# A change to a kernel

A Trainium2 kernel in raw Bass. Each change is traced through the code before it is run; then its result is given, and at the end why.

## The inputs

From the reference program:

~~~python
kernel_name = 'mk_sandwich_d1_jaxref_r8_e312d3'
~~~

The reference program's inputs, by name, type and shape:

~~~text
L0_attn_x: float32 [16, 256, 128]
L0_attn_W_qkv: float32 [128, 384]
L0_attn_b_qkv: float32 [384]
L0_attn_W_out: float32 [128, 128]
L0_attn_b_out: float32 [128]
L0_ffn_Wfc_s: float32 [128, 512]
L0_ffn_bfc_s: float32 [512]
L0_ffn_Wproj_s: float32 [512, 128]
L0_ffn_bproj_s: float32 [128]
L0_ffn_Wr: float32 [128, 8]
L0_ffn_Wfc: float32 [8, 128, 512]
L0_ffn_bfc: float32 [8, 512]
L0_ffn_Wproj: float32 [8, 512, 128]
L0_ffn_bproj: float32 [8, 128]
~~~

## The kernel

This version passes the check below. Parts that the changes do not touch are left out, as marked.

~~~python
import struct
from contextlib import ExitStack
import concourse.bass as bass
from concourse import mybir
ALU = mybir.AluOpType
ACT = mybir.ActivationFunctionType
F32 = mybir.dt.float32
BF16 = mybir.dt.bfloat16
F32R = mybir.dt.float32r
I32 = mybir.dt.int32
U32 = mybir.dt.uint32
AX_X = mybir.AxisListType.X
P = 128
D = 128
H, E = 16, 8
L = 256
TILES = 4
STEP = TILES * P
HID = 512
CH = HID // P
NE = 8
BLK = 256
FEAT_EPS = 1e-4
# ... lines 24 to 26 left out
def bf16_parts(value):
    parts = []
    for _ in range(3):
        bits = struct.unpack("<I", struct.pack("<f", value))[0] & 0xFFFF0000
        parts.append(struct.unpack("<f", struct.pack("<I", bits))[0])
        value -= parts[-1]
    return parts
def sandwich_kernel(nc, x, w_qkv, b_qkv, w_out, b_out, wfc_s, bfc_s, wproj_s, bproj_s, wr, wfc, bfc, wproj,
# ... lines 35 to 38 left out
    NS = TOKENS // STEP
# ... lines 40 to 44 left out
    EARLY = -(-(2 * STEP * COUNTED - NE * (BLK - 1)) // BLK)
    LIST = TOKENS + BLK
    ROW = D + 1
    WROW = HID + CH * D + CH + D
    B1_AT = HID + CH * D
    B2_AT = B1_AT + CH
# ... lines 51 to 58 left out
    with ExitStack() as ctx:
        def sb(name, shape, dt=F32):
            return ctx.enter_context(nc.sbuf_tensor(name, shape, dt))
        def bank(name, shape, dt=F32):
            return ctx.enter_context(nc.psum_tensor(name, shape, dt))
        def sem(name):
            return ctx.enter_context(nc.semaphore(name))
        ident = sb("ident", [P, P])
        ones3 = sb("ones3", [P, P], BF16)
        head_ones = sb("head_ones", [P, H])
        before = sb("before", [P, P], BF16)
        ones_bf = sb("ones_bf", [P, P], BF16)
        iota8 = sb("iota8", [P, NE])
        list_base = sb("list_base", [P, NE])
        dest = sb("dest", [P, NS, 2, TILES], I32)
        neg_half = sb("neg_half", [P, NT // 2])
        ln_eps = sb("ln_eps", [P, TILES])
        minus_one = sb("minus_one", [P, TILES])
# ... lines 77 to 82 stand in the diff
        taken = [0]
        def early(*shape):
            size = 1
            for n in shape:
                size *= n
            part = shared[:, taken[0]:taken[0] + size]
            taken[0] += size
            if len(shape) == 2:
                return part.rearrange("p (a b) -> p a b", a=shape[0])
            if len(shape) == 3:
                return part.rearrange("p (a b c) -> p a b c", a=shape[0], b=shape[1])
            return part
# ... lines 95 to 101 left out
        w2s_sb = sb("w2s_sb", [P, CH, D])
        NBIAS = NE * CH + CH
# ... lines 104 to 109 left out
        bk_col, bv_col = bkv_col[:, 0:1], bkv_col[:, 1:2]
# ... lines 111 to 113 left out
        b12 = sb("b12", [P, NE, CH + D])
# ... lines 115 to 135 left out
        xn_t = early(STEP)
        e_qk = early(2, STEP)
        r_qk = early(2, STEP)
        q0 = early(STEP)
        KV = sb("KV", [P, E, STEP])
        vr = sb("vr", [P, E, STEP])
        KC = early(STEP)
        pden = early(STEP)
        rden = sb("rden", [P, TILES, H])
        rden8 = early(TILES, E, H)
        qn = early(STEP)
        Z = sb("Z", [P, E, STEP])
# ... lines 148 to 150 left out
        xt2 = sb("xt2", [P, STEP])
        hs = sb("hs", [P, CH, STEP])
# ... lines 153 to 199 left out
        bT = bank("bT", [P, STEP])
        bA = bank("bA", [P, STEP])
        bB = bank("bB", [P, STEP])
        bV = [bank(f"bV{n}", [P, STEP]) for n in range(2)]
        bO = bank("bO", [P, STEP])
        bS = bank("bS", [P, STEP])
        bH = bank("bH", [P, STEP])
        bK = bV[0]
        ps_den, ps_keep = bB[:, 0:TILES * H], bS[:].bitcast(BF16)
        def ps_lg(i):
            return (bS if isinstance(i, int) and i >= NS else bB)[:, 64:64 + TILES * NE]
        def ps_rank(i):
            return (bS if isinstance(i, int) and i >= NS else bH)[:, 128:128 + TILES * NE]
        blk_t = [bT[:, 0:BLK], bH[:, 0:BLK]]
        blk_h = [[bV[0], bV[1]], [bA, bB]]
        blk_y = [bO, bS]
        half_bank = [blk_y[(NB - 2) % 2], blk_y[(NB - 1) % 2]]
        def y_bank(b, m):
# ... lines 218 to 223 stand in the diff
            consts setup_pe setup_dve setup_act ln0_late k_first k_eps
            ln0_mv ln0_st ve0_ready pow0_done ln0_rstd xn_first keep_ready xn_ready t0_done xnt_ready q_mm k_mm v_mm q_read k_read v_ready qk_ready
            kv_prod kc_ready kv_sum p_ready den_done den_inv rden_ready exp_done qn_ready z0_ready z_ready z1_ready out_done
            ln1_st ln1_mv ve1_ready ve2_ready pow1_done pow2_done ln1_rstd attn_ready x1_ready sq_done ln2_rstd
            xn2_ready rows_ready t2_done xt2_ready
            fc_done w1s_hi w1s_lo xt2_rest xt2_lo gelu_done sh_done sh_read
            lg_done lg_read top_ready idx_ready hot_ready hot_both chosen_ready rank_done pair_red acc_red acc_ready
            place_ready placed_ready pos_ready scattered scattered_late
            pads_ready spare_in cnt_done cnt_read tab table_ready ends_ready tails_in
            blk_tp blk_xhi blk_whi blk_wlo blk_tr blk_fc blk_gelu blk_mm2 blk_yr
            half_mm2 half_yr diag_ready
            gate_exp gate_w fin_zero fin_sh fin_sum fin_st fin_mv fin_ve fin_pow fin_shift fin_n fin_done out_stored""".split()
# ... lines 236 to 270 left out
        def from_on(b, first):
            return not isinstance(b, int) or b >= first
        def store(sp, g):
            sp.wait_ge(s["fin_done"], g + 1)
            sp.dma_start(out_rows[g * STEP:(g + 1) * STEP, :].rearrange("(t p) d -> p t d", p=P),
                         SH[:, TILES * g:TILES * (g + 1)]).then_inc(s["out_stored"], 16)
        @block.sync
        def _(sp):
# ... lines 279 to 281 left out
            n = NE * CH
            sp.dma_start(bias_rows[0:n, :], bfc.rearrange("e (c p) -> (e c) p", p=P)).then_inc(s["bias_in"], 16)
            sp.dma_start(bias_rows[n:n + CH, :], bfc_s.rearrange("(c p) -> c p", p=P)).then_inc(s["bias_in"], 16)
            sp.dma_start(X[:, TILES:2 * TILES, :], xt(TILES, 2 * TILES)).then_inc(s["x_second"], 16)
            sp.wait_ge(s["consts"], 1)
            for k, src in enumerate((b_out, bproj_s)):
                sp.dma_start(bias_raw[0:96:32, k],
                             src.rearrange("(o d) -> o d", o=1).broadcast_to([3, D])).then_inc(s["rows_in"], 16)
# ... lines 290 to 294 left out
            def rotate(st):
                sp.wait_ge(s["v_ready"], st + 1)
                for d in range(1, E):
                    m = d * H
                    sp.dma_start(vr[0:P - m, d], vr[m:P, 0]).then_inc(vr_in[d // 2], 16)
                    sp.dma_start(vr[P - m:P, d], vr[0:m, 0]).then_inc(vr_in[d // 2], 16)
            def pack(e):
                sp.dma_start(packed[e, :, 0:HID], wfc[e]).then_inc(s["packed_w"], 16)
                sp.dma_start(packed[e, :, HID:B1_AT].rearrange("p (c n) -> p c n", c=CH),
                             wproj[e].rearrange("(c p) n -> p c n", p=P)).then_inc(s["packed_w"], 16)
            rotate(0)
            sp.dma_start(b12[:, :, CH:CH + D], bproj.rearrange("(o e) d -> o e d", o=1).broadcast_to([P, NE, D])
# ... lines 307 to 335 left out
            def load_block(b, n, turn):
# ... lines 337 to 341 left out
                if from_on(b, NBUF):
# ... lines 343 to 357 left out
            for g in range(SPLIT):
                for j in range(TILES):
                    at = 2 * (g * STEP + j * P)
# ... lines 361 to 363 left out
            for g in range(SPLIT, NS):
                sp.dma_start(Y[g // PER_Y][:, g % PER_Y].rearrange("p t k d -> p t (k d)"),
                             results[2 * g * STEP:2 * (g + 1) * STEP, :]
# ... lines 367 to 375 left out
        @block.gpsimd
        def _(pool):
            g = nc.gpsimd
            g.memset(bias_raw[:], 0.0).then_inc(s["consts"], 1)
            g.memset(bias3[:], 0.0)
            g.memset(ones3[:], 0.0)
            g.memset(ident[:], 0.0)
            g.memset(before[:], 1.0)
            g.memset(ones_bf[:], 1.0)
            g.memset(keep[:], 1.0)
            g.memset(neg_half[:], -0.5)
            g.memset(ln_eps[:], LN_EPS)
# ... lines 388 to 393 stand in the diff
            g.memset(one8[:], 1.0).then_inc(s["consts"], 1)
            pool.wait_ge(s["consts"], 2)
            g.affine_select(out=ident[:], in_=ident[:], compare_op=ALU.not_equal, fill=1.0, base=0,
                            pattern=[[-1, P]], channel_multiplier=1)
            g.memset(keep[:].rearrange("p (s l) -> p s l", l=L)[:, :, 0:1], 0.0)
            g.affine_select(out=before[:], in_=before[:], compare_op=ALU.is_gt, fill=0.0, base=0,
                            pattern=[[1, P]], channel_multiplier=-1).then_inc(s["consts"], 1)
            def root0(a, b, count):
                g.tensor_tensor(rstd0[:, a:b], ve0[:, a:b], neg_half[:, 0:b - a], ALU.pow
                                ).then_inc(s["pow0_done"], 1)
                pool.wait_ge(s["pow0_done"], count)
                g.tensor_tensor(shift0[:, a:b], neg_mean0[:, a:b], rstd0[:, a:b], ALU.mult
# ... lines 406 to 457 left out
            g.iota(dest[:], [[2 * STEP, NS], [1, 2], [2 * P, TILES]], base=0, channel_multiplier=2)
            g.iota(steps16[:], [[0, NE], [BLK, LIST // BLK - 1]], base=0, channel_multiplier=0,
                   allow_small_or_imprecise_dtypes=True)
            g.iota(bnum[:], [[1, NB], [0, NE]], base=0, channel_multiplier=0, allow_small_or_imprecise_dtypes=True)
            g.iota(b256[:], [[BLK, NB]], base=0, channel_multiplier=0,
                   allow_small_or_imprecise_dtypes=True).then_inc(s["consts"], 1)
            pool.wait_ge(s["rows_in"], 32)
            parts = [0]
            def bias_part_done(ins):
                parts[0] += 1
                ins.then_inc(s["bias_parts"], 1)
                pool.wait_ge(s["bias_parts"], parts[0])
            bias_part_done(g.tensor_copy(bias_f, bias_raw[:]))
            for n in range(3):
# ... lines 472 to 477 stand in the diff
                    bias_part_done(g.tensor_tensor(bias_f, bias_f, bias_part[n][:], ALU.subtract))
            def fill_pads():
                for k in range(0, PADS, 3):
                    ins = g.memset(pads[:, k:k + 3], 0.0)
                ins.then_inc(s["pads_ready"], 1)
                pool.wait_ge(s["pads_ready"], 1)
                g.iota(pads[:].bitcast(I32)[:, :, :, D:ROW], [[BLK, PADS], [P, 2], [0, 1]], base=PAIRS,
                       channel_multiplier=1).then_inc(s["pads_ready"], 1)
            def scatters(i, first, last):
                if first == 0:
                    pool.wait_ge(s["pos_ready"], i - 1)
# ... lines 489 to 500 left out
            def route_chosen(i):
                pool.wait_ge(s["hot_ready"], i - 1)
                if from_on(i, 3):
# ... lines 504 to 511 left out
            def route_placed(i):
                pool.wait_ge(s["place_ready"], i - 1)
                if from_on(i, 3):
                    pool.wait_ge(s["pos_ready"], i - 2)
                g.tensor_tensor(placed[:], onehot[:], place[:].unsqueeze(1).broadcast_to([P, 2, TILES, NE]),
# ... lines 517 to 520 left out
            def iteration(i, head, tail, nxt, routed):
                if tail:
# ... lines 523 to 527 left out
                if nxt and routed:
                    route_gaps(i)
                    route_chosen(i)
                if tail:
# ... lines 532 to 535 left out
                if nxt and routed:
# ... lines 537 to 539 left out
                if tail and not nxt:
                    inv_std2(i)
                if nxt:
                    pool.wait_ge(s["kv_sum"], 4 * i + 1)
                    pool.wait_ge(s["qn_ready"], i + 1)
                    if from_on(i, 1):
# ... lines 546 to 548 left out
                if nxt and routed:
                    route_placed(i)
                if tail and nxt:
# ... lines 552 to 554 left out
                if routed:
# ... lines 556 to 586 left out
        def _(act):
# ... lines 588 to 594 left out
            a.activation(neg_ident[:], ident[:], ACT.Copy, scale=-1.0)
            def normal(which, dst, src, ready, count, total=None):
                act.wait_ge(s[f"ln{which}_rstd"], count)
                alone(act)
                for j in range(TILES):
                    ins = a.activation(dst(j), src(j), ACT.Identity, bias=shift[:, which, j:j + 1],
                                       scale=rstd[:, which, j:j + 1],
                                       accum_out=None if total is None else total[:, j:j + 1])
# ... lines 603 to 606 left out
            def ln0_apply(st):
                act.wait_ge(s["ln0_rstd"], 3 if from_on(st, 4) else 2)
                act.wait_ge(s["t0_done"], st)
                alone(act)
                for j in range(TILES):
                    ins = a.activation(xn[:, j], Xt(st, j), ACT.Identity, bias=col(shift0, st, j),
                                       scale=col(rstd0, st, j))
                ins.then_inc(s["xn_ready"], 1)
            def ln0_first():
                act.wait_ge(s["ln0_rstd"], 1)
                for j in range(TILES):
                    a.activation(xn[:, j], Xt(0, j), ACT.Identity, bias=col(shift0, 0, j),
                                 scale=col(rstd0, 0, j)).then_inc(s["xn_first"], 1)
            def late_sums():
                act.wait_ge(x_in[1], 16)
                for j in range(NT // 2, NT):
                    ins = a.activation(SH[:, j], X[:, j], ACT.Identity,
                                       accum_out=sum0[:, j - NT // 2:j - NT // 2 + 1])
                ins.then_inc(s["ln0_late"], 1)
            def late_squares():
                act.wait_ge(s["ln0_late"], 2)
                for j in range(NT // 2, NT):
                    ins = a.activation(SH[:, j], X[:, j], ACT.Square, bias=neg_mean0[:, j:j + 1],
                                       accum_out=sq0[:, j - NT // 2:j - NT // 2 + 1])
                ins.then_inc(s["ln0_late"], 1)
            def squares_of_x1(i):
                act.wait_ge(s["x1_ready"], i)
                alone(act)
                for j in range(TILES):
                    ins = a.activation(attn[:, j], Xt(i - 1, j), ACT.Square, scale=float(D),
                                       bias=neg_sum2[:, j:j + 1], accum_out=sq2[:, j:j + 1])
                ins.then_inc(s["sq_done"], 1)
            def rows_to_project(st, again):
                act.wait_ge(s["t0_done"], st + 1)
                if again:
                    act.wait_ge(s["v_mm"], st)
                a.activation(xn_t[:], bT[:], ACT.Copy).then_inc(s["xnt_ready"], 1)
            def qk_maps(st, again):
                act.wait_ge(s["q_mm"], st + 1)
                if again:
                    act.wait_ge(s["qk_ready"], 2 * st)
# ... lines 648 to 653 stand in the diff
            def v_rows(st, again):
# ... lines 655 to 664 stand in the diff
                a.activation(e_qk[:, 0], bA[:], ACT.Exp, bias=bq_scaled[:], scale=E ** -0.5)
                a.activation(r_qk[:, 0], bA[:], ACT.Relu, bias=bq_scaled[:],
                             scale=E ** -0.5).then_inc(s["q_read"], 1)
                v_rows(0, False)
                act.wait_ge(s["k_mm"], 1)
                a.activation(e_qk[:, 1], bB[:], ACT.Exp, bias=bk_col).then_inc(s["k_first"], 1)
                a.activation(r_qk[:, 1], bB[:], ACT.Relu, bias=bk_col).then_inc(s["k_read"], 1)
            def setup_weights():
                act.wait_ge(s["setup_pe"], 3)
                for half, bank in enumerate((bO, bV[1])):
                    ins = a.activation(wout_rot[:, 4 * half:4 * half + 4],
                                       bank[:].rearrange("p (a d) -> p a d", a=4), ACT.Copy)
                ins.then_inc(s["setup_act"], 1)
                act.wait_ge(s["w_rest"], 48)
                a.activation(w1s_hi[:], w1s_sb[:], ACT.Copy).then_inc(s["w1s_hi"], 1)
            act.wait_ge(s["w_first"], 32)
            for m in range(3):
                ins = a.activation(wqkv_sb[:, m], wqkv_raw[:, m * D:(m + 1) * D].rearrange("p (h e) -> p e h", h=H),
                                   ACT.Copy)
            ins.then_inc(s["setup_act"], 1)
# ... lines 685 to 688 left out
            def gelus(st, first, last, banks=(bH,) * CH):
                for c in range(first, last):
                    act.wait_ge(s["fc_done"], CH * st + c + 1)
                    a.activation(hs[:, c], banks[c][:], ACT.Gelu_apprx_tanh,
                                 bias=bias_cols[:, NE * CH + c:NE * CH + c + 1]).then_inc(s["gelu_done"], 1)
            def shared_out(st):
                act.wait_ge(s["sh_done"], st + 1)
                a.activation(SH[:, bass.ds(TILES * st, TILES), :], bA[:].rearrange("p (t d) -> p t d", t=TILES),
                             ACT.Copy).then_inc(s["sh_read"], 1)
            def rows_of(i):
                act.wait_ge(s["xn2_ready"], i - 1)
                if from_on(i, 3) and not second_set(i):
                    act.wait_ge(s["scattered"], 16 * 2 * TILES * (min(i - 2, COUNTED) if isinstance(i, int) else i - 2))
                rows = rows_of_step[second_set(i)]
                for k in range(2):
                    a.activation(rows[:, k, :, 0:D], xn2[:], ACT.Copy)
                dst = dest[:, i - 2] if isinstance(i, int) else \
                    dest[:, bass.ds(i - 2, 1)].rearrange("p o k t -> p (o k) t")
                a.activation(rows[:].bitcast(I32)[:, :, :, D:ROW].rearrange("p k t o -> p k (t o)"), dst, ACT.Copy
                             ).then_inc(s["rows_ready"], 1)
            def rest_of_x(i):
                if from_on(i, 3):
                    act.wait_ge(s["fc_done"], CH * (i - 2))
                act.wait_ge(s["xt2_rest"], i - 1)
                a.activation(xt2_lo[:], bT[:], ACT.Copy).then_inc(s["xt2_lo"], 1)
            def attention_out(i):
                if from_on(i, 2):
                    act.wait_ge(s["sq_done"], i - 1)
                normal(1, lambda j: attn[:, j], lambda j: bO[:, j * D:(j + 1) * D], "attn_ready", i, attn_sum)
            def second_norm(i):
                if from_on(i, 2):
                    act.wait_ge(s["t2_done"], i - 1)
                    act.wait_ge(s["rows_ready"], i - 1)
                normal(2, lambda j: xn2[:, j], lambda j: Xt(i - 1, j), "xn2_ready", i)
            def second_input(i, bank=bT):
                act.wait_ge(s["t2_done"], i)
                a.activation(xt2[:], bank[:], ACT.Copy).then_inc(s["xt2_ready"], 1)
            def iteration(i, head, tail, nxt, routed):
                if not head:
                    rest_of_x(i)
                    rows_of(i)
                    gelus(i - 2, 0, CH, spread_h)
# ... lines 731 to 746 stand in the diff
                if from_on(i, 1):
                    act.wait_ge(s["exp_done"], i)
                a.activation(rden8[:], rden[:].unsqueeze(2).broadcast_to([P, TILES, E, H]), ACT.Copy
                             ).then_inc(s["rden_ready"], 1)
# ... lines 751 to 757 stand in the diff
                    squares_of_x1(i)
                if isinstance(i, int) and i == 0:
                    setup_weights()
                if routed:
                    shared_out(i - 2)
# ... lines 763 to 770 stand in the diff
                    second_norm(i)
                    act.wait_ge(s["t2_done"], i)
                    if from_on(i, 2):
                        act.wait_ge(s["fc_done"], CH * (i - 1))
                    a.activation(xt2_hi[:], bT[:], ACT.Copy)
                    second_input(i)
            all_iterations(act, iteration)
            def step(b, n, turn):
                at = b if isinstance(b, int) else -1
                if at == 0:
                    attention_out(NS)
                if not isinstance(b, int) or b < NB:
                    act.wait_ge(wb_in[n], 16 * turn(0) + 16)
                    if from_on(b, 2):
                        act.wait_ge(s["blk_fc"], b - 1)
                    a.activation(w_hi[n % 2][:], wb[n][:, 0:HID], ACT.Copy).then_inc(s["blk_whi"], 1)
# ... lines 787 to 791 left out
                if from_on(b, 1):
                    m = (n - 1) % NBUF
                    act.wait_ge(s["blk_fc"], b)
                    if from_on(b, 3):
                        act.wait_ge(s["blk_mm2"], b - 2)
                    for c in range(CH):
                        ins = a.activation(hb[m % 2][:, c],
                                           blk_h[m % 2][c // 2][:, (c % 2) * BLK:(c % 2 + 1) * BLK],
                                           ACT.Gelu_apprx_tanh, bias=wb[m][:, B1_AT + c:B1_AT + c + 1])
# ... lines 801 to 810 left out
            def shared_in(g):
                act.wait_ge(s["fin_zero"], CLEAR_ORDER.index(g) + 1)
                a.activation(fin_bank[g][:], SH[:, TILES * g:TILES * (g + 1)].rearrange("p t d -> p (t d)"),
                             ACT.Copy).then_inc(s["fin_sh"], 1)
            for c in range(CH):
                gelus(NS - 1, c, c + 1, late_h)
                shared_in(CLEAR_ORDER[c])
            for g in CLEAR_ORDER[CH:]:
                shared_in(g)
            for n in range(NS):
                m = n % 3
                act.wait_ge(s["fin_shift"], n + 1)
                for j in range(TILES):
                    ins = a.activation(SH[:, TILES * n + j], fin_bank[n][:, j * D:(j + 1) * D], ACT.Identity,
                                       bias=shift[:, m, j:j + 1], scale=rstd[:, m, j:j + 1])
# ... lines 826 to 828 left out
        def _(pe):
            t = nc.tensor
            def warm_up(n, bank=bH):
                for _ in range(n):
                    t.matmul(bank[:].rearrange("p (t d) -> p t d", t=TILES), zeros[:],
                             zeros[:].unsqueeze(1).broadcast_to([P, TILES, D]), start=True, stop=True)
            pe.wait_ge(s["consts"], 2)
            warm_up(6)
            pe.wait_ge(s["consts"], 3)
            pe.wait_ge(s["bias_in"], 48)
            pe.wait_ge(s["setup_dve"], 1)
            t.transpose(bS[:, 0:NBIAS], bias_rows[:], ident[0:NBIAS, 0:NBIAS])
            t.transpose(bS[:, 64:67], bqkv_rows[:].rearrange("r e h -> r (e h)"), ident[0:3, 0:3]
                        ).then_inc(s["setup_pe"], 1)
            pe.wait_ge(s["w_first"], 32)
            t.transpose(bO[:, 0:D], wout_sb[:], ident[:]).then_inc(s["setup_pe"], 1)
            warm_up(3)
            def transposes(src, done, bank=bT):
                for j in range(TILES):
                    ins = t.matmul(bank[:, j * P:(j + 1) * P], src[:, j], ident[:], start=(j == 0), stop=True,
                                   is_transpose=True, skip_group_check=True)
                ins.then_inc(s[done], 1)
            def add_bias(bank, which):
                t.matmul(bank[:].rearrange("p (t d) -> p t d", t=TILES), ones3[:],
                         bias3[:, which].unsqueeze(1).broadcast_to([P, TILES, D]), start=True, stop=False,
                         skip_group_check=True)
            def ln0_transposes(st):
                pe.wait_ge(s["xn_ready"], st)
                if from_on(st, 3):
                    pe.wait_ge(s["xt2_lo"], st - 2)
                transposes(xn, "t0_done")
            def project(st, again):
                pe.wait_ge(s["xnt_ready"], st + 1)
                if from_on(st, 3):
                    pe.wait_ge(s["sh_read"], st - 2)
                t.matmul(bA[:], w3[:, 0:D], xn_t[:], start=True, stop=True).then_inc(s["q_mm"], 1)
                if not again:
                    t.matmul(bH[:], w3[:, 2 * D:3 * D], xn_t[:], start=True, stop=True).then_inc(s["v_mm"], 1)
                if again:
# ... lines 868 to 875 stand in the diff
                ins = t.matmul(bT[:, j * P:(j + 1) * P], xn[:, j], ident[:], start=(j == 0), stop=True,
                               is_transpose=True, skip_group_check=True)
            ins.then_inc(s["t0_done"], 1)
            pe.wait_ge(s["setup_act"], 1)
            project(0, False)
            pe.wait_ge(s["setup_dve"], 3)
            w2t = wout_t[:].rearrange("p a e h -> p (a e h)")
            for d in range(E):
# ... lines 884 to 893 stand in the diff
                t.matmul(bank[:], lo, xt2_hi[:], start=False, stop=True).then_inc(s["fc_done"], 1)
            def proj(st, c):
                pe.wait_ge(s["gelu_done"], CH * st + c + 1)
                for j in range(TILES):
                    ins = t.matmul(bA[:, j * D:(j + 1) * D], hs[:, c, j * P:(j + 1) * P], w2s_sb[:, c],
# ... lines 899 to 905 stand in the diff
            def out_part(st, part):
                if part:
                    pe.wait_ge(s["z_ready"], 3 * st + part)
                else:
                    pe.wait_ge(s["z0_ready"], st + 1)
                if part == 1 and not (isinstance(st, int) and st == NS - 1):
                    pe.wait_ge(s["z1_ready"], st + 1)
                for d in ((0,), (1, 2, 3), (4, 5), (6, 7))[part]:
                    for j in range(TILES):
                        ins = t.matmul(bO[:, j * D:(j + 1) * D], Z[:, d, j * P:(j + 1) * P], wout_rot[:, d],
                                       start=False, stop=True, skip_group_check=True)
                if part == 3:
                    ins.then_inc(s["out_done"], 1)
            def logits(i):
                if isinstance(i, int) and i == NS:
                    pe.wait_ge(s["kv_sum"], 4 * NS)
                elif isinstance(i, int) and i > NS:
                    pe.wait_ge(s["acc_ready"], i - 2)
                else:
                    pe.wait_ge(s["k_read"], i + 1)
                for j in range(TILES):
                    ins = t.matmul(ps_lg(i)[:, j * NE:(j + 1) * NE], xt2[:, j * P:(j + 1) * P], wr_sb[:],
                                   start=True, stop=True)
                ins.then_inc(s["lg_done"], 1)
            def ranks(i):
                pe.wait_ge(s["chosen_ready"], i - 1)
                rk = ps_rank(i).rearrange("p (t e) -> p t e", t=TILES)
                t.matmul(ps_rank(i), before[:], chosen[:].rearrange("p t e -> p (t e)"), start=True,
                         stop=False, skip_group_check=True)
                for j in range(TILES - 1):
                    n = TILES - 1 - j
                    t.matmul(rk[:, j + 1:, :], ones_bf[:],
                             chosen[:, j, :].unsqueeze(1).broadcast_to([P, n, NE]), start=False, stop=False,
                             skip_group_check=True)
                t.matmul(rk, ones_bf[:], chosen_acc[:].unsqueeze(1).broadcast_to([P, TILES, NE]), start=False,
                         stop=True, skip_group_check=True).then_inc(s["rank_done"], 1)
            def rest_of_x(i):
                pe.wait_ge(s["xt2_ready"], i)
                t.matmul(bT[:], neg_ident[:], xt2_hi[:], start=False, stop=True, skip_group_check=True
                         ).then_inc(s["xt2_rest"], 1)
            def iteration(i, head, tail, nxt, routed):
                again = from_on(i, 1)
                ga = from_on(i, 3)
                if isinstance(i, int) and i == 2:
                    pe.wait_ge(s["w1s_lo"], 1)
                if not head:
                    pe.wait_ge(s["xt2_ready"], i - 1)
                    logits(i)
                    proj_bias(i - 2)
                    pe.wait_ge(s["xt2_lo"], i - 1)
                    pe.wait_ge(s["kv_prod"], E // 2 * NS)
                    pe.wait_ge(s["qn_ready"], NS)
                    pe.wait_ge(s["place_ready"], i - 2)
                    pe.wait_ge(s["cnt_read"], 1)
                    for c in range(CH):
                        fc(i - 2, c, True, spread_h[c])
                    ranks(i)
                    for c in range(CH):
                        proj(i - 2, c)
# ... lines 965 to 977 stand in the diff
                    pe.wait_ge(s["p_ready"], i + 1)
                    if routed:
                        pe.wait_ge(s["lg_read"], i - 1)
                    t.matmul(ps_den, ones3[:], eps3[:].broadcast_to([P, TILES * H]), start=True, stop=False,
                             skip_group_check=True)
                    for j in range(TILES):
                        ins = t.matmul(ps_den[:, j * H:(j + 1) * H], pden[:, j * P:(j + 1) * P], head_ones[:],
# ... lines 985 to 995 stand in the diff
                        ins = t.transpose(bB[:, j * P:(j + 1) * P],
                                          rden8[:, j].rearrange("p e h -> p (e h)"), ident[:])
                    ins.then_inc(s["exp_done"], 1)
                if nxt:
# ... lines 1000 to 1006 stand in the diff
                    pe.wait_ge(s["attn_ready"], i)
                else:
# ... lines 1009 to 1014 stand in the diff
                    t.matmul(bB[:, 0:NE], ones_bf[:], chosen_acc[:], start=True, stop=True
                             ).then_inc(s["cnt_done"], 1)
                out_part(i, 0)
# ... lines 1018 to 1034 stand in the diff
                t.matmul(bS[:, 0:NE], ones_bf[:], chosen_acc[:], start=True, stop=False, skip_group_check=True)
                for j in range(TILES):
                    ins = t.matmul(bS[:, 0:NE], ones_bf[:], chosen[:, j, :], start=False, stop=True,
                                   skip_group_check=True)
                ins.then_inc(s["cnt_done"], 1)
            def rows_turned(b, n, turn):
                pe.wait_ge(xb_in[n], 16 * turn(0) + 16)
                if from_on(b, 2):
                    pe.wait_ge(s["blk_tr"], b - 1)
                for c in range(2):
                    ins = t.transpose(blk_t[n % 2][:, c * P:(c + 1) * P], xb[n][:, c, 0:D], ident[:])
                ins.then_inc(s["blk_tp"], 1)
            def first_layer(b, n, turn):
# ... lines 1048 to 1050 left out
                if from_on(b, 3):
# ... lines 1052 to 1055 left out
                for c in range(CH):
# ... lines 1057 to 1062 left out
            def second_layer(b, n):
                m = (n - 2) % NBUF
                pe.wait_ge(s["blk_gelu"], b - 1)
                if from_on(b, 4):
# ... lines 1067 to 1074 left out
                for r in range(2):
# ... lines 1076 to 1080 left out
                    for c in range(CH):
                        ins = t.matmul(bank_y[:, r * D:(r + 1) * D], hb[m % 2][:, c, r * P:(r + 1) * P],
                                       wb[m][:, HID + c * D:HID + (c + 1) * D],
                                       start=(c == 0 and (halves or r == 0)), stop=True, skip_group_check=True)
# ... lines 1085 to 1087 left out
            def step(b, n, turn):
# ... lines 1089 to 1099 left out
                if from_on(b, 1) and (not isinstance(b, int) or b - 1 < NB):
                    first_layer(b, n, turn)
                if at == 3:
                    pe.wait_ge(s["xt2_ready"], NS)
                    logits(NS + 1)
                if at == 4:
                    ranks(NS + 1)
                    total()
                if from_on(b, 2):
                    second_layer(b, n)
            over_blocks(pe, step, extra=2)
            def cleared(g):
                t.matmul(fin_bank[g][:].rearrange("p (t d) -> p t d", t=TILES), zeros[:],
                         zeros[:].unsqueeze(1).broadcast_to([P, TILES, D]), start=True, stop=False,
                         skip_group_check=True).then_inc(s["fin_zero"], 1)
            def routed_in(g):
# ... lines 1116 to 1119 left out
                for j in range(TILES):
                    if g < SPLIT:
                        pe.wait_ge(y_part[TILES * g + j], 16)
                    for k in range(2):
                        ins = t.matmul(fin_bank[g][:, j * D:(j + 1) * D], diag[:, TILES * g + j, k],
                                       Y[g // PER_Y][:, g % PER_Y, j, k], start=False, stop=True,
                                       skip_group_check=True)
# ... lines 1127 to 1129 left out
            for c in range(CH):
# ... lines 1131 to 1134 left out
            for c in range(CH):
                proj(NS - 1, c)
                cleared(CLEAR_ORDER[c + 1])
            for g in CLEAR_ORDER[CH + 1:]:
# ... lines 1139 to 1143 left out
        def _(dve):
# ... lines 1145 to 1181 left out
            v.tensor_copy(b12[:, :, 0:CH], bias_cols[:, 0:NE * CH].rearrange("p (e c) -> p e c", e=NE))
# ... lines 1183 to 1197 left out
            def prod(i, pair):
                if pair == 0 and from_on(i, 1):
                    dve.wait_ge(s["z1_ready"], i)
                dve.wait_ge(vr_in[pair], (64 if pair else 32) * (i + 1))
                v.tensor_tensor(KV[:, 2 * pair:2 * pair + 2], bK[:].unsqueeze(1).broadcast_to([P, 2, STEP]),
                                vr[:, 2 * pair:2 * pair + 2], ALU.mult).then_inc(s["kv_prod"], 1)
# ... lines 1204 to 1207 left out
            def zed(i, part):
# ... lines 1209 to 1214 left out
                v.tensor_tensor(Z[:, first:first + n], KV[:, first:first + n],
                                qn[:].unsqueeze(1).broadcast_to([P, n, STEP]), ALU.mult).then_inc(s["z_ready"], 1)
# ... lines 1217 to 1219 left out
            def route_top(i):
                dve.wait_ge(s["lg_read"], i - 1)
                if from_on(i, 3):
# ... lines 1223 to 1233 left out
            def route_hot(i):
                dve.wait_ge(s["top_ready"], 2 * TILES * (i - 1))
                v.tensor_tensor(onehot[:], topi[:, :, 0:2].rearrange("p t k -> p k t").unsqueeze(3)
                                .broadcast_to([P, 2, TILES, NE]),
                                iota8[:].unsqueeze(1).unsqueeze(1).broadcast_to([P, 2, TILES, NE]),
                                ALU.is_equal).then_inc(s["hot_ready"], 1)
            def route_chosen(i):
                dve.wait_ge(s["hot_ready"], i - 1)
                if from_on(i, 3):
# ... lines 1243 to 1248 left out
            def route_place(i):
                dve.wait_ge(s["rank_done"], i - 1)
                v.tensor_tensor(place[:], ps_rank(i).rearrange("p (t e) -> p t e", t=TILES),
                                list_base[:].unsqueeze(1).broadcast_to([P, TILES, NE]),
                                ALU.add).then_inc(s["place_ready"], 1)
            def route_placed(i):
# ... lines 1255 to 1259 left out
                v.tensor_tensor(placed[:], onehot[:], place[:].unsqueeze(1).broadcast_to([P, 2, TILES, NE]),
                                ALU.mult).then_inc(s["placed_ready"], 1)
            def route_pos(i):
                dve.wait_ge(s["placed_ready"], i - 1)
                if from_on(i, 3) and not second_set(i):
                    dve.wait_ge(s["scattered"], 16 * 2 * TILES * (min(i - 2, COUNTED) if isinstance(i, int) else i - 2))
                pos = pos_of_step[second_set(i)]
                with nc.allow_low_precision(reason="one term of each sum is a row number, the others are zero"):
# ... lines 1268 to 1282 left out
            def list_blocks(counts, compare):
                link(v.tensor_tensor(full16[:], counts.unsqueeze(2).broadcast_to([1, NE, M]), steps16[:], compare))
                link(v.tensor_reduce(nblk[:], full16[:], AX_X, ALU.add))
            def block_experts(first, last, ends_of):
                k = last - first
                link(v.tensor_tensor(past[:, 0:k], bnum[:, 0:k], ends_of.unsqueeze(1).broadcast_to([1, k, NE]),
# ... lines 1289 to 1291 left out
            def block_rows(first, last):
                k, at = last - first, tabf[:, NB + first:NB + last]
                link(v.tensor_tensor(pastj[:, 0:k], past[:, 0:k], jump[:].unsqueeze(1).broadcast_to([1, k, NE]),
# ... lines 1295 to 1325 left out
            def iteration(i, head, tail, nxt, routed):
                again = from_on(i, 1)
                alone_here = routed and not nxt
# ... lines 1329 to 1334 left out
                    sums_of(1, lambda j: bO[:, j * D:(j + 1) * D])
                    mean_var(1, i)
                    route(i)
                    return
                if head and not again:
                    dve.wait_ge(s["q_read"], 1)
                    v.scalar_tensor_tensor(out=q0[:], in0=e_qk[:, 0], scalar=1.0, in1=r_qk[:, 0],
                                           op0=ALU.min, op1=ALU.add).then_inc(s["qk_ready"], 1)
                    dve.wait_ge(s["k_first"], 1)
                    v.tensor_scalar(e_qk[:, 1], e_qk[:, 1], 1.0, FEAT_EPS, ALU.min, ALU.add
                                    ).then_inc(s["k_first"], 1)
                    dve.wait_ge(s["k_read"], 1)
# ... lines 1347 to 1358 stand in the diff
                    dve.wait_ge(s["kc_ready"], i + 1)
                    if again:
                        dve.wait_ge(s["den_done"], i)
                    v.scalar_tensor_tensor(out=pden[:], in0=q0[:], scalar=FEAT_EPS, in1=KC[:], op0=ALU.add,
                                           op1=ALU.mult).then_inc(s["p_ready"], 1)
                    prod(i, 0)
                    prod(i, 1)
                if tail:
                    dve.wait_ge(s["out_done"], i)
                    sums_of(1, lambda j: bO[:, j * D:(j + 1) * D])
                if alone_here:
                    logits_in(i)
                if tail:
                    mean_var(1, i)
                if routed:
# ... lines 1374 to 1379 left out
                if routed:
# ... lines 1381 to 1383 left out
                if head:
                    dve.wait_ge(s["den_done"], i + 1)
                    if again:
# ... lines 1387 to 1393 left out
                if head:
                    dve.wait_ge(s["exp_done"], i + 1)
                    v.scalar_tensor_tensor(out=qn[:], in0=q0[:], scalar=FEAT_EPS, in1=bB[:], op0=ALU.add,
                                           op1=ALU.mult).then_inc(s["qn_ready"], 1)
                    prod(i, 3)
                if routed:
# ... lines 1400 to 1402 left out
                if not nxt:
                    count(1)
                if head:
                    dve.wait_ge(s["qn_ready"], i + 1)
                    if again:
                        dve.wait_ge(s["out_done"], i)
                    if not nxt:
# ... lines 1410 to 1413 left out
                    if routed and nxt:
# ... lines 1415 to 1419 left out
                if not nxt:
# ... lines 1421 to 1437 left out
            def both_gates(n):
# ... lines 1439 to 1443 left out
                v.tensor_tensor(dst, ident[:].unsqueeze(1).broadcast_to([P, 2, P]), w.broadcast_to([P, 2, P]),
                                ALU.mult).then_inc(s["diag_ready"], 1)
            def step(b, n, turn):
                if not isinstance(b, int) or b < NB:
                    dve.wait_ge(s["blk_tp"], b + 1)
                    if from_on(b, 2):
# ... lines 1450 to 1466 left out
                if from_on(b, 2):
# ... lines 1468 to 1473 left out
                    if from_on(b, NBUF + 2):
# ... lines 1475 to 1482 left out
                    else:
                        v.tensor_tensor(yb[m][:], y_bank(b, m)[:, 0:2 * D].rearrange("p (r d) -> p r d", r=2),
                                        wb[m][:, B2_AT:WROW].unsqueeze(1).broadcast_to([P, 2, D]),
# ... lines 1486 to 1538 left out
~~~

## The check

Each version is built for the chip and then run in the instruction-level simulator with its race detector on. The run must end, and the outputs must be finite and agree with the reference within bounds. A version can fail by a data race, a semaphore race, a deadlock, NaN or inf, wrong values, a read of memory that it has not written, or a refusal by the build. The simulator fills memory that was never written with NaN and refuses most reads of bytes that still belong to an earlier tile.

## Change 1, to the kernel above

~~~diff
--- before.py
+++ after.py
@@ -77,6 +77,7 @@
         keep = sb("keep", [P, STEP], BF16)
         zeros = sb("zeros", [P, P], BF16)
         eps3 = sb("eps3", [P, 1], BF16)
+        feat3 = sb("feat3", [P, 1], BF16)
         neg_ident = sb("neg_ident", [P, P], F32R)
         shared = sb("shared", [P, NT * 2 * P])
         diag = shared[:].rearrange("p (n k d) -> p n k d", n=NT, k=2)
@@ -218,6 +219,7 @@
             return bO if isinstance(b, int) and b == 3 else blk_y[m % 2]
         late_h = [bH, bV[1], bV[0], bB]
         CLEAR_ORDER = [0, 6, 3, 2, 1, 4, 5]
+        pair_h = [bH, bV[1], bH, bV[1]]
         spread_h = [bH, bV[0], bV[1], bB]
         fin_bank = [bT, bB, bV[0], bV[1], bO, bS, bH, bA]
         names = """waited x_first x_second w_first w_rest bias_in rows_in b2_in bias_parts packed_w packed_b
@@ -388,6 +390,7 @@
             g.memset(minus_one[:], -1.0)
             g.memset(zeros[:], 0.0)
             g.memset(eps3[:], 0.0)
+            g.memset(feat3[:], 0.0)
             g.memset(chosen_acc[:], 0.0)
             g.memset(cum_done[:], 0.0)
             g.memset(done[:], 0.0)
@@ -472,6 +475,7 @@
                 row = slice(32 * n, 32 * n + 1)
                 bias_part_done(g.memset(ones3[row, :], 1.0))
                 bias_part_done(g.memset(eps3[row, :], bf16_parts(DEN_EPS)[n]))
+                bias_part_done(g.memset(feat3[row, :], bf16_parts(FEAT_EPS)[n]))
                 bias_part_done(g.tensor_copy(bias_part[n][:], bias_f))
                 bias_part_done(g.tensor_copy(bias3[row], bias_part[n][row]))
                 if n < 2:
@@ -648,6 +652,7 @@
                 a.activation(e_qk[:, 0], bA[:], ACT.Exp, bias=bq_scaled[:], scale=E ** -0.5)
                 a.activation(r_qk[:, 0], bA[:], ACT.Relu, bias=bq_scaled[:],
                              scale=E ** -0.5).then_inc(s["q_read"], 1)
+                v_rows(st, again)
                 act.wait_ge(s["k_mm"], st + 1)
                 a.activation(e_qk[:, 1], bB[:], ACT.Exp, bias=bk_col)
                 a.activation(r_qk[:, 1], bB[:], ACT.Relu, bias=bk_col).then_inc(s["k_read"], 1)
@@ -655,10 +660,7 @@
                 act.wait_ge(s["v_mm"], st + 1)
                 if again:
                     act.wait_ge(s["kv_prod"], E // 2 * st)
-                a.activation(vr[:, 0], (bA if again else bH)[:], ACT.Identity, bias=bv_col).then_inc(s["v_ready"], 1)
-            def k_plus_eps(st):
-                act.wait_ge(s["k_read"], st + 1)
-                a.activation(r_qk[:, 1], r_qk[:, 1], ACT.Copy, bias=FEAT_EPS).then_inc(s["k_eps"], 1)
+                a.activation(vr[:, 0], (bV[1] if again else bH)[:], ACT.Identity, bias=bv_col).then_inc(s["v_ready"], 1)
             def first_maps():
                 act.wait_ge(s["setup_dve"], 2)
                 act.wait_ge(s["q_mm"], 1)
@@ -731,16 +733,15 @@
                     return
                 if routed and nxt:
                     rest_of_x(i)
-                    gelus(i - 2, 0, 1)
                     act.wait_ge(s["lg_done"], i - 1)
                     if from_on(i, 3):
                         act.wait_ge(s["top_ready"], 2 * TILES * (i - 2))
                     a.activation(lg[:], ps_lg(i).rearrange("p (t e) -> p t e", t=TILES), ACT.Copy
                                  ).then_inc(s["lg_read"], 1)
-                    gelus(i - 2, 1, 3)
+                    gelus(i - 2, 0, 3, pair_h)
                 elif routed:
                     rest_of_x(i)
-                    gelus(i - 2, 0, 3)
+                    gelus(i - 2, 0, 3, pair_h)
                 if tail:
                     attention_out(i)
                 act.wait_ge(s["den_inv"], i + 1)
@@ -751,7 +752,7 @@
                 if nxt:
                     ln0_apply(i + 1)
                 if routed:
-                    gelus(i - 2, 3, 4)
+                    gelus(i - 2, 3, 4, pair_h)
                 if nxt:
                     rows_to_project(i + 1, True)
                 if tail:
@@ -763,8 +764,6 @@
                     rows_of(i)
                 if nxt:
                     qk_maps(i + 1, True)
-                    v_rows(i + 1, True)
-                    k_plus_eps(i + 1)
                 if isinstance(i, int) and i == 0:
                     late_squares()
                 if tail:
@@ -868,8 +867,9 @@
                     pe.wait_ge(s["qn_ready"], st)
                 t.matmul(bB[:], w3[:, D:2 * D], xn_t[:], start=True, stop=True).then_inc(s["k_mm"], 1)
                 if again:
-                    pe.wait_ge(s["q_read"], st + 1)
-                    t.matmul(bA[:], w3[:, 2 * D:3 * D], xn_t[:], start=True, stop=True).then_inc(s["v_mm"], 1)
+                    if from_on(st, 3):
+                        pe.wait_ge(s["gelu_done"], CH * (st - 2))
+                    t.matmul(bV[1][:], w3[:, 2 * D:3 * D], xn_t[:], start=True, stop=True).then_inc(s["v_mm"], 1)
             w3 = wqkv_sb[:].rearrange("p m e h -> p (m e h)")
             for j in range(TILES):
                 pe.wait_ge(s["xn_first"], j + 1)
@@ -884,10 +884,12 @@
                 dst = (bO, bV[1])[d // 4][:, (d % 4) * D:(d % 4 + 1) * D]
                 ins = t.transpose(dst, w2t[:, d * H:d * H + D], ident[:])
             ins.then_inc(s["setup_pe"], 1)
-            pe.wait_ge(s["bias_parts"], 15)
-            def fc(st, c, again, bank=bH):
-                if again or c >= 1:
-                    pe.wait_ge(s["gelu_done"], CH * st + (c if bank is bH else 0))
+            pe.wait_ge(s["bias_parts"], 18)
+            def fc(st, c, again, bank):
+                if bank is pair_h[c] and c >= 2:
+                    pe.wait_ge(s["gelu_done"], CH * st + c - 1)
+                elif again:
+                    pe.wait_ge(s["gelu_done"], CH * st)
                 hi, lo = [part[:, c * P:(c + 1) * P] for part in (w1s_hi, w1s_lo)]
                 t.matmul(bank[:], hi, xt2_lo[:], start=True, stop=False)
                 t.matmul(bank[:], hi, xt2_hi[:], start=False, stop=False)
@@ -899,7 +901,13 @@
                                    start=False, stop=True, skip_group_check=True)
                 if c == CH - 1:
                     ins.then_inc(s["sh_done"], 1)
+            def k_plus_eps(st):
+                pe.wait_ge(s["qk_ready"], 2 * st + 1)
+                t.matmul(bK[:], ones3[:], feat3[:].broadcast_to([P, STEP]), start=False, stop=True,
+                         skip_group_check=True).then_inc(s["k_eps"], 1)
             def proj_bias(st):
+                if isinstance(st, int) and st + 2 < NS or not isinstance(st, int):
+                    pe.wait_ge(s["q_read"], st + 3)
                 if from_on(st, 1):
                     pe.wait_ge(s["sh_read"], st)
                 add_bias(bA, 1)
@@ -965,13 +973,14 @@
                     return
                 if routed:
                     pe.wait_ge(s["xt2_ready"], i - 1)
+                    logits(i)
                     proj_bias(i - 2)
                     pe.wait_ge(s["xt2_lo"], i - 1)
                     if ga:
                         pe.wait_ge(s["place_ready"], i - 2)
-                    fc(i - 2, 0, ga)
-                    logits(i)
-                    fc(i - 2, 1, ga)
+                    fc(i - 2, 0, ga, pair_h[0])
+                    pe.wait_ge(s["v_ready"], i + 1)
+                    fc(i - 2, 1, ga, pair_h[1])
                     proj(i - 2, 0)
                 if head:
                     pe.wait_ge(s["k_read"], i + 1)
@@ -985,11 +994,12 @@
                                        start=False, stop=True, skip_group_check=True)
                     ins.then_inc(s["den_done"], 1)
                 if routed:
-                    fc(i - 2, 2, ga)
-                if routed:
+                    fc(i - 2, 2, ga, pair_h[2])
                     proj(i - 2, 1)
-                    fc(i - 2, 3, ga)
+                    fc(i - 2, 3, ga, pair_h[3])
                     proj(i - 2, 2)
+                    pe.wait_ge(s["gelu_done"], CH * (i - 2) + 3)
+                    ranks(i)
                 if head:
                     pe.wait_ge(s["rden_ready"], i + 1)
                     for j in range(TILES):
@@ -1000,7 +1010,6 @@
                     ln0_transposes(i + 1)
                 if routed:
                     proj(i - 2, 3)
-                    ranks(i)
                 if nxt:
                     project(i + 1, True)
                 if again:
@@ -1009,6 +1018,7 @@
                     pe.wait_ge(s["setup_act"], 2)
                 add_bias(bO, 0)
                 if not nxt:
+                    pe.wait_ge(s["gelu_done"], CH * (NS - 2))
                     warm_up(6, bV[1])
                     pe.wait_ge(s["acc_ready"], COUNTED)
                     pe.wait_ge(s["qn_ready"], NS)
@@ -1018,17 +1028,17 @@
                 if not nxt:
                     warm_up(8, bV[1])
                 out_part(i, 1)
+                if nxt:
+                    k_plus_eps(i + 1)
                 if tail:
                     if nxt:
                         pe.wait_ge(s["xnt_ready"], i + 2)
                     pe.wait_ge(s["xn2_ready"], i)
                     transposes(xn2, "t2_done")
                 out_part(i, 2)
-                if tail and not nxt:
+                if tail:
                     rest_of_x(i)
                 out_part(i, 3)
-                if tail and nxt:
-                    rest_of_x(i)
             pe.wait_ge(s["w_rest"], 48)
             all_iterations(pe, iteration)
             def total():
@@ -1347,12 +1357,14 @@
                     dve.wait_ge(s["k_first"], 2)
                     v.tensor_tensor(bK[:], e_qk[:, 1], r_qk[:, 1], ALU.add).then_inc(s["qk_ready"], 1)
                 elif head:
-                    dve.wait_ge(s["k_eps"], i)
+                    dve.wait_ge(s["k_read"], i + 1)
                     for half, dst in ((1, bK), (0, q0)):
                         v.scalar_tensor_tensor(out=dst[:], in0=e_qk[:, half], scalar=1.0, in1=r_qk[:, half],
                                                op0=ALU.min, op1=ALU.add).then_inc(s["qk_ready"], 1)
                 if head:
                     dve.wait_ge(s["qk_ready"], 2 * i + 2)
+                    if again:
+                        dve.wait_ge(s["k_eps"], i)
                     v.tensor_tensor_scan(KC[:], keep[:], bK[:], 0.0, ALU.mult,
                                          ALU.add).then_inc(s["kc_ready"], 1)
                 if head:
~~~

### Trace

1. The hunks in order.
- `feat3` is a new `[P, 1]` BF16 SBUF tensor.
- `pair_h = [bH, bV[1], bH, bV[1]]` is new.
- Pool zeroes `feat3`, then fills rows 0, 32 and 64 inside `bias_part_done`.
- ACT: `v_rows` moves inside `qk_maps`, between the Q reads and the K reads. V is read from `bV[1]` instead of `bA`. ACT's `k_plus_eps` goes. Gelus use `pair_h`.
- PE `project`: the V matmul goes to `bV[1]`. The wait `q_read >= st + 1` goes and `gelu_done >= CH*(st-2)` comes for st >= 3.
- PE: `bias_parts` 15 becomes 18. `fc` has new waits. A new PE `k_plus_eps` adds into `bK`. `proj_bias` waits on `q_read`.
- PE iteration: `logits` comes earlier, `v_ready` is waited before fc 1, `ranks` moves earlier, `gelu_done` is waited before the warm-ups, and `rest_of_x` comes before `out_part(i, 3)`.
- DVE: waits `k_read`, then `k_eps >= i` before the scan.

2. `bias_parts`. Before, there was one copy, then four per n for three n, plus a subtraction for n = 0 and 1: 1 + 12 + 2 = 15. With `feat3` it is 1 + 15 + 2 = 18, which matches the new wait. That wait also puts all `feat3` rows before their first matmul read. Space: two bytes per partition before padding, which is small.

3. `fc` with `pair_h`. Take i = 3, st = 1. c = 0 (bH) waits `gelu_done >= 4`. c = 1 (bV[1]) waits 4. c = 2 (bH) waits 4 + 1 = 5, gelu 0 of this step. c = 3 (bV[1]) waits 6, gelu 1. For st = 0, c = 2 waits 1 and c = 3 waits 2. In `spread_h`, c = 2 is `bV[1]` against `pair_h[2]` = `bH`, so the `elif again` arm waits for the whole previous step. Each reuse has its reader ahead of it.

4. V in `bV[1]` against fc 1. PE runs `pe.wait_ge(s["v_ready"], i + 1)` first, and ACT increments `v_ready` on the read of step i's V in iteration i-1. The other direction at st = 3 is `gelu_done >= 4`, all gelus of step 0, which iteration 2 issues before `rows_to_project(3, True)`. The steady state holds.

5. Is `bV[1]` free at st = 1, where the `from_on(st, 3)` wait is absent? Its earlier contents come from setup: `dst = (bO, bV[1])[d // 4]...` with `t.transpose(dst, ...)`, then the third `setup_pe` increment. The reader is ACT's `setup_weights`: `for half, bank in enumerate((bO, bV[1]))`, an activation into `wout_rot`, then `setup_act`, which reaches 2 there.

6. ACT's order in iteration 0: `ln0_apply(1)`, `rows_to_project(1, True)` (`xnt_ready` reaches 2), then `if isinstance(i, int) and i == 0: setup_weights()`, then `qk_maps(1, True)`. So the increment that PE waits for comes before the read of `bV[1]`.

7. PE's order in iteration 0: transposes of rden8, `ln0_transposes(1)`, `project(1, True)`. The waits in `project(1, True)` are `xnt_ready >= 2` and `qn_ready >= 1`; both `from_on(st, 3)` arms are off. Then Q goes to `bA`, K to `bB`, and V to `bV[1]` with `start=True`. `pe.wait_ge(s["setup_act"], 2)` stands in the else arm of `if again:` after `project`, so it comes too late for this matmul.

8. Does `qn_ready >= 1` bring `setup_weights` with it? DVE increments it after `exp_done >= 1`. PE gives that after `rden_ready`, which ACT increments before `ln0_apply(1)`. None of these is after `setup_weights`. The only earlier `setup_act` wait on PE is for 1, the wqkv copies. No edge closes this.

9. What ordered it before: the V matmul wrote `bA` after `q_read >= st + 1`, and for st = 1 that read sits in `qk_maps(1)`, after `setup_weights` in ACT's FIFO. With that wait gone, even the indirect edge is lost. The two engines therefore touch one bank unordered: ACT reads 512 columns of `bO`, then 512 of `bV[1]`, while PE streams Q, K and then V. The Trainium skill's PSUM page says that a TensorE write and a ScalarE read in the same bank and quadrant at once are a collision that hardware does not arbitrate. Under another timing `wout_rot[:, 4:8]` would receive V instead of the rotated weights.

10. The PE `k_plus_eps`. The count: `qk_ready` is 2 after step 0, and step 1 writes `bK` first, giving 3 = 2*1 + 1. DVE then waits `k_eps >= 1` before the scan. ACT's `qk_maps(i+1)` precedes its `t2_done` wait, so the printed lines show no cycle here. The matmul uses `start=False` onto bytes that DVE wrote in `bV[0]`. By the Trainium skill's PSUM page, such data is added to only where a matmul left the written bit set. The PE lines before `k_plus_eps(1)` write bH, bS, bO, bV[1], bT, bA and bB, never bV[0]. If the bits start clear, step 1 keeps only epsilon in K. If they start set, as on a fresh process, the sum is right. On a chip, this second exposure depends on the initial state.

11. The moved `ranks(i)`. It waits `gelu_done >= CH*(i-2)+3`, which covers the bH read of gelu 2, and `chosen_ready` inside. The next bH write, fc 0 of iteration i+1, waits `place_ready >= i-1`. Part of DVE's routing order is left out, so its relation to `exp_done` cannot be completed. `proj_bias(i-2)` waits `q_read >= i+1`, which is Q of step i read from bA, and that is the right count.

12. `rest_of_x` before `out_part(i, 3)` writes bT after `xt2_ready >= i`, which ACT gives in `second_input`. That depends on `t2_done`, issued earlier on PE, and needs no `out_done`. This move holds.

13. Ranking. The unordered pair in iteration 0, PE's V matmul for step 1 into `bV[1]` against ACT's `setup_weights` read of `bV[1]`, has no edge on any schedule, and it is met before step 1's `bK` addition. The written-bit matter comes later and, on a chip, rests on the starting bits. The forecast is a data race reported on `bV[1]`.

Verdict before the run: it fails with a data race (chance of passing: 5 in 100).

### Result

The version failed with a data race.

~~~text
PsumBankConflict: PSUM bank conflict (core 0): PE WRITE(bV1) and the earlier Activation READ(bV1) both use PSUM bank 4, partitions 0-31, and nothing orders them: the earlier instruction is Activation instruction #42 and engine PE is only synchronized with Activation instructions through #40.
Prior Instruction I-1920 : ACT Activation out=[dt.float32@wout_rot_set+512:[[1024, 128], [1, 512]]] in=[dt.float32@bV1_set:[[512, 128], [1, 512]], 0, 1, 0] func=ActivationFunctionType.Copy  update:S[setup_act]++1
Current Instruction I-2640 :  PE Matmult out=[dt.float32@bV1_set:[[512, 128], [1, 512]]] in=[dt.float32@shared_set+512:[[8192, 128], [1, 512]], dt.float32@wqkv_sb_set+256:[[384, 128], [1, 128]]] start_tensor_calc=True stop_tensor_calc=True tile_size=(128, 128) tile_position=(0, 0)  update:S[v_mm]++1
~~~

## Why change 1 failed

Another version passed the same check. Against the failing version:

~~~diff
--- before.py
+++ after.py
@@ -841,7 +841,8 @@
                         ).then_inc(s["setup_pe"], 1)
             pe.wait_ge(s["w_first"], 32)
             t.transpose(bO[:, 0:D], wout_sb[:], ident[:]).then_inc(s["setup_pe"], 1)
-            warm_up(3)
+            warm_up(2)
+            warm_up(1, bK)
             def transposes(src, done, bank=bT):
                 for j in range(TILES):
                     ins = t.matmul(bank[:, j * P:(j + 1) * P], src[:, j], ident[:], start=(j == 0), stop=True,
@@ -869,6 +870,8 @@
                 if again:
                     if from_on(st, 3):
                         pe.wait_ge(s["gelu_done"], CH * (st - 2))
+                    if isinstance(st, int) and st == 1:
+                        pe.wait_ge(s["setup_act"], 2)
                     t.matmul(bV[1][:], w3[:, 2 * D:3 * D], xn_t[:], start=True, stop=True).then_inc(s["v_mm"], 1)
             w3 = wqkv_sb[:].rearrange("p m e h -> p (m e h)")
             for j in range(TILES):
~~~

In iteration 0, ACT issues `rows_to_project(1, True)`, then `setup_weights()`, which reads `bO` and then `bV[1]`, and only then `qk_maps(1, True)`. On PE, `project(1, True)` waits for `xnt_ready >= 2` and `qn_ready >= 1`, then writes V into `bV[1]`. Neither wait covers `setup_weights`: `qn_ready` goes back to `rden_ready`, which is earlier on ACT. The `gelu_done` wait is off at st = 1, and `setup_act >= 2` is waited only after `project`. The message agrees: PE is synchronized through #40, likely the `xn_t` copy, and the read is #42, the second of the two weight copies.

Before the change V went to `bA` after `q_read >= st + 1`. For st = 1 that increment follows `setup_weights` in ACT's queue.

The repair's `pe.wait_ge(s["setup_act"], 2)` at st == 1 cures this, since the increment sits on the `bV[1]` read itself. `warm_up(1, bK)` serves the written bits, not this race.

The deciding rule is in the message and in the Trainium skill's PSUM page: two engines in one bank and quadrant need an order. That page has hardware raise an error and return wrong data on overlap, so a run on a chip would end with an error, and most likely with wrong weights in `wout_rot[:, 4:8]`, whenever the two overlap.

The trace in hindsight. The forecast was right. Steps 7 and 8 decided it, with the ACT order from step 6; the message names that very pair. The counts hold: 1 + 15 + 2 = 18, and `qk_ready` 2*1 + 1 = 3. Step 11's routing order rested on left-out lines and stays unproved by the printed code. Step 10's written-bit exposure was not run in the failing version, because the race came first. The passing version does not have it: `warm_up(1, bK)` is a `start=True` matmul over all 512 columns of `bV[0]`, which sets the bits before `k_plus_eps(1)`.

To carry over. When a matmul output moves to another PSUM bank and its old wait is dropped, list that bank's setup-time readers and check that the first trip waits for them, since a wait guarded by `from_on(st, 3)` leaves st = 1 open.
